# A change to a kernel

A Trainium2 kernel in Tile. Each change is traced through the code before it is run; then its result is given, and at the end why.

## The inputs

The reference program's inputs, by name, type and shape:

~~~text
x: float32 [8, 256, 256]
ctx_2048: float32 [8, 256, 512]
itok_Bx1_68_817: int32 [8, 1]
mask_BxS2_fk1: float32 [8, 256]
mask_BxS2_ik0: int32 [8, 256]
mask_BxS2_if0: int32 [8, 256]
L0_attn_wq_w: float32 [256, 256]
L0_attn_wk_w: float32 [256, 256]
L0_attn_wv_w: float32 [256, 256]
L0_attn_q_norm_w: float32 [256]
L0_attn_k_norm_w: float32 [256]
L0_attn_alpha_w: float32 [1, 16384]
L0_attn_theta_w: float32 [1, 16384]
L0_attn_eta_w: float32 [1, 16384]
L0_attn_mem_w0: float32 [512, 256]
L0_attn_mem_w1: float32 [256, 512]
L0_attn_mem_ln_w: float32 [256]
L0_xattn_W_src: float32 [512, 512]
L0_xattn_b_src: float32 [512]
L0_xattn_W_tgt: float32 [256, 256]
L0_xattn_b_tgt: float32 [256]
L0_xattn_W_out: float32 [256, 512]
L0_xattn_b_out: float32 [256]
L0_ffn_Wg: float32 [8, 256, 256]
L0_ffn_Wu: float32 [8, 256, 256]
L0_ffn_Wd: float32 [8, 256, 256]
L0_ffn_Wr: float32 [256, 8]
L0_ffn_temperature: float32 [1]
L1_attn_W_toP: float32 [256, 128]
L1_attn_W_U: float32 [256, 128, 4]
L1_attn_W_F: float32 [256, 128]
L1_attn_W_V: float32 [128, 4]
L1_attn_W_lam: float32 [128, 64]
L1_attn_B_mat: float32 [128, 64]
L1_attn_C_mat: float32 [64, 128]
L1_attn_W_fromP: float32 [128, 256]
L1_xattn_b: float32 [256]
L1_ffn_router_w: float32 [32, 256]
L1_ffn_router_bias: float32 [32]
L1_ffn_gate_w: float32 [32, 128, 256]
L1_ffn_up_w: float32 [32, 128, 256]
L1_ffn_down_w: float32 [32, 256, 128]
L1_ffn_sgate_w: float32 [512, 256]
L1_ffn_sup_w: float32 [512, 256]
L1_ffn_sdown_w: float32 [256, 512]
L2_attn_Wq: float32 [256, 256]
L2_attn_Wk: float32 [256, 256]
L2_attn_Wv: float32 [256, 256]
L2_attn_Wo: float32 [256, 256]
L2_attn_ln_w: float32 [256]
L2_attn_ln_b: float32 [256]
L2_xattn_b: float32 [1]
L2_ffn_w_gate: int32 [768, 256]
L2_ffn_w_up: int32 [768, 256]
L2_ffn_w_down: int32 [256, 768]
L3_attn_Wq: float32 [256, 256]
L3_attn_bq: float32 [256]
L3_attn_Wk: float32 [256, 256]
L3_attn_bk: float32 [256]
L3_attn_Wv: float32 [256, 256]
L3_attn_bv: float32 [256]
L3_attn_Wo: float32 [256, 256]
L3_attn_bo: float32 [256]
L3_attn_Wq_lsr: float32 [16, 16, 32]
L3_attn_Wk_lsr: float32 [16, 16, 32]
L3_xattn_W_in: float32 [256, 256]
L3_xattn_b_in: float32 [256]
L3_xattn_g_res: float32 [256]
L3_xattn_g_init: float32 [512]
L3_ffn_w1: float32 [256, 1024]
L3_ffn_b1: float32 [1024]
L3_ffn_w2: float32 [1024, 256]
L3_ffn_b2: float32 [256]
~~~

## The kernel

This version passes the check below. Parts that the changes do not touch are left out, as marked.

~~~python
import math
from contextlib import ExitStack
import numpy as np
import concourse.bass as bass
import concourse.tile as tile
from concourse import mybir
from concourse._compat import with_exitstack
from concourse.masks import make_identity
F32 = mybir.dt.float32
I32 = mybir.dt.int32
BF16 = mybir.dt.bfloat16
AF = mybir.ActivationFunctionType
ALU = mybir.AluOpType
AX = mybir.AxisListType
PSUM = bass.MemoryType.PSUM
P = 128
B, S, D = 8, 256, 256
N = B * S
NT = N // P
# ... lines 20 to 26 left out
def k_of(ap, k):
    return ap.rearrange("p (k n) -> p k n", k=k)
class Decoder:
    def __init__(self, ctx, tc, dram, out):
        self.tc, self.nc, self.dram, self.out = tc, tc.nc, dram, out
        nc = self.nc
        pool = lambda name, bufs, **kw: ctx.enter_context(tc.tile_pool(name=name, bufs=bufs, **kw))
        self.const = pool("const", 1)
        self.res = pool("res", 1)
# ... lines 36 to 41 stand in the diff
            nc.sync.dma_start(xb, dram["x"][b].rearrange("(h p) d -> p h d", p=P))
            self.x.append(xb)
        self.xn = self.res.tile([P, NT, D], F32, tag="xn", name="xn")
        self.xnT = self.res.tile([P, 2, N], F32, tag="xnT", name="xnT")
        self.ident = self.const.tile([P, P], F32, tag="ident", name="ident")
        make_identity(nc, self.ident)
        self.ones = self.filled("ones", [P, P], 1.0)
        self.eps5 = self.filled("eps5", [P, 1], 1e-5)
        self.eps6 = self.filled("eps6", [P, 1], 1e-6)
# ... lines 51 to 53 left out
        self.tri = self.const.tile([P, 3, P], BF16, tag="tri", name="tri")
        nc.gpsimd.tensor_copy(self.tri[:, 0, :], self.ident)
        nc.gpsimd.tensor_copy(self.tri[:, 1:3, :].rearrange("p a s -> p (a s)"), self.cst[:, C_CAUSAL : C_CAUSAL + S])
    def filled(self, name, shape, value):
        t = self.const.tile(shape, F32, tag=name, name=name)
        self.nc.vector.memset(t, value)
        return t
    def weights(self, src, dtype=F32):
        n = src.shape[1]
        t = self.ring.tile([P, SLOT], dtype, tag="w", name="w")
        self.nc.sync.dma_start(t[:, :n], src)
        return t
    def slot(self):
        return self.ring.tile([P, SLOT], F32, tag="w", name="w")
    def row(self, name, pool, dtype=F32):
        shape = [P, self.dram[name].shape[1]]
        t = pool.tile(shape, dtype, tag=f"row_{name}", name=f"row_{name}", bufs=1)
        self.nc.scalar.dma_start(t, self.dram[name].to_broadcast(shape))
        return t
    def plain(self, name, pool):
        src = self.dram[name]
# ... lines 75 to 96 stand in the diff
            self.nc.vector.tensor_copy(dst, src)
        else:
            self.nc.scalar.copy(dst, src)
    def transposed(self, dst, srcs):
        for g in range(0, len(srcs), 4):
# ... lines 102 to 108 stand in the diff
        self.nc.vector.reciprocal(dst, dst)
    def tile_of(self, t):
        return self.x[t // 2][:, t % 2, :]
    def moments(self):
        nc = self.nc
        stats = self.small.tile([P, NT, 6], F32, tag="stats", name="stats", bufs=1)
        mv = self.small.tile([P, NT, 2], F32, tag="mv", name="mv", bufs=1)
        rstd = self.small.tile([P, NT], F32, tag="rstd", name="rstd", bufs=1)
        for t in range(NT):
            nc.vector.bn_stats(stats[:, t, :], self.tile_of(t))
            nc.vector.bn_aggr(mv[:, t, :], stats[:, t, :])
        self.rsqrt(rstd, mv[:, :, 1], 1.0, self.eps5)
        return mv, rstd
    def centred(self, dst, src, mv, rstd, t):
        self.nc.vector.tensor_scalar(
            dst, src, mv[:, t, 0:1], rstd[:, t : t + 1], op0=ALU.subtract, op1=ALU.mult
        )
    def norm(self, transpose=True):
        mv, rstd = self.moments()
        for t in range(NT):
            self.centred(self.xn[:, t, :], self.tile_of(t), mv, rstd, t)
        if transpose:
            self.transpose_xn()
    def transpose_xn(self):
        for k in range(2):
            for g in range(4):
                self.transposed(
                    self.xnT[:, k, g * 512 : (g + 1) * 512],
                    [self.xn[:, 4 * g + i, k * P : (k + 1) * P] for i in range(4)],
                )
    def add_to_x(self, b, h, value):
        xt = self.x[b] if h is None else self.x[b][:, h, :]
        self.nc.vector.tensor_tensor(xt, xt, value, ALU.add)
    def wides(self, pool, name, bufs, dh, ones=()):
        R = 32 if dh == 16 else 64
        out = []
        for i in range(bufs):
            t = pool.tile([P, 2, 512 // R, R], F32, tag=f"{name}{i}", name=f"{name}{i}", bufs=1)
            self.nc.gpsimd.memset(t, 0.0)
            for c in ones:
# ... lines 149 to 263 stand in the diff
        for t in range(NT):
            nc.vector.max(v8[:, t, :], s[:, t, :])
        seg, above, same, count = (pool.tile([P, NT, e], F32, tag=f"tk{i}", name=f"tk{i}") for i in range(4))
        nc.vector.memset(seg, 1.0)
        nc.vector.memset(seg[:, :, 0:1], 0.0)
        least = v8[:, :, k - 1 : k].to_broadcast([P, NT, e])
        nc.vector.tensor_tensor(above, s, least, ALU.is_gt)
        nc.vector.tensor_tensor(same, s, least, ALU.is_equal)
        room = pool.tile([P, NT], F32, tag="room", name="room")
        nc.vector.tensor_reduce(room, above, axis=AX.X, op=ALU.add)
        nc.vector.tensor_scalar(room, room, -1.0, float(k), op0=ALU.mult, op1=ALU.add)
        flat = lambda a: a.rearrange("p t e -> p (t e)")
        nc.vector.tensor_tensor_scan(flat(count), flat(seg), flat(same), 0.0, op0=ALU.mult, op1=ALU.add)
        nc.vector.tensor_tensor(count, count, room.unsqueeze(2).to_broadcast([P, NT, e]), ALU.is_le)
        nc.vector.tensor_tensor(same, same, count, ALU.mult)
        nc.vector.tensor_tensor(above, above, same, ALU.add)
        return above
    def normalise(self, pool, w, least):
        nc = self.nc
        e = w.shape[2]
        total = pool.tile([P, NT], F32, tag="total", name="total")
        nc.vector.tensor_reduce(total, w, axis=AX.X, op=ALU.add)
        nc.vector.tensor_scalar_max(total, total, least)
        nc.vector.reciprocal(total, total)
        nc.vector.tensor_tensor(w, w, total.unsqueeze(2).to_broadcast([P, NT, e]), ALU.mult)
    def by_expert(self, pool, w):
        e = w.shape[2]
        wT = pool.tile([e, N], F32, tag="wT", name="wT")
        for g in range(4):
            ps = self.ps_t.tile([P, 512], F32, tag="tp", name="tp")
            for i in range(4):
                self.nc.tensor.transpose(ps[:e, i * P : (i + 1) * P], w[:, 4 * g + i, :], self.ident)
            self.evac(wT[:, g * 512 : (g + 1) * 512], ps[:e, :])
        return wT
    def experts(self, pool, units, wT):
        nc = self.nc
        for blk in range(4):
            cols = bass.ts(blk, 512)
            acc = self.ps_a.tile([P, 4, D], F32, tag="acc", name="acc")
# ... lines 303 to 321 left out
    def l0_attn(self):
        nc, tc, dram = self.nc, self.tc, self.dram
# ... lines 324 to 327 left out
        with tc.tile_pool(name="l0a", bufs=1) as one, tc.tile_pool(name="l0a2", bufs=2) as two:
# ... lines 329 to 352 left out
            sums = self.bank(2, 3, B, 2)
# ... lines 354 to 373 left out
            for c in range(4):
                at = lambda a: a[:, c // 2, c % 2 : c % 2 + 1]
                kv = two.tile([P, 4, 512], F32, tag="kv", name="kv")
# ... lines 377 to 383 left out
                for i in range(4):
                    ps = self.bank(512)
# ... lines 386 to 393 left out
                kT = one.tile([P, 2, 512], F32, tag="kT", name="kT")
# ... lines 395 to 400 left out
                for i in range(4):
                    ps = self.bank(512)
# ... lines 403 to 447 left out
                dw1 = self.ps_a.tile([P, 4, D], F32, tag="acc", name="acc")
# ... lines 449 to 452 left out
                for i in range(4):
                    ps = self.bank(512)
# ... lines 455 to 459 left out
                sq = self.small.tile([P, 4], F32, tag="sq", name="sq")
# ... lines 461 to 484 left out
            for blk in range(4):
                q = two.tile([P, 4, 512], F32, tag="kv", name="q")[:, :, :D]
                ss = self.small.tile([P, 4], F32, tag="ss", name="ss")
                for i in range(4):
                    t = 4 * blk + i
                    ps = self.bank(D)
# ... lines 491 to 498 left out
                qT = one.tile([P, 2, 512], F32, tag="kT", name="qT")
                for k in range(2):
                    self.transposed(qT[:, k, :], [q[:, i, k * P : (k + 1) * P] for i in range(4)])
                hT = one.tile([P, 4, 512], F32, tag="hT", name="hT")
                for j in range(4):
                    ps = self.bank(512)
                    self.mm(ps, *[(w0T[:, k, j * P : (j + 1) * P], qT[:, k, :]) for k in range(2)])
                    nc.scalar.activation(hT[:, j, :], ps, AF.Silu)
                r = self.small.tile([P, 4], F32, tag="r", name="r")
                ys = [self.bank(2, D) for _ in range(2)]
# ... lines 509 to 518 left out
                nc.gpsimd.tensor_tensor(z, z, q, ALU.add)
                for j in range(2):
                    self.add_to_x(2 * blk + j, None, z[:, 2 * j : 2 * j + 2, :])
    def l0_xattn(self, pool):
        nc, dram = self.nc, self.dram
        self.norm()
        wsrc = k_of(self.weights(dram["l0x_wsrc"]), 4)
        w = self.weights(dram["l0x_w"])
        wtgt, wout = k_of(w[:, :512], 2), k_of(w[:, 512:1536], 4)
        bsrc, btgt, bout = (self.row(f"l0x_b{n}", pool) for n in ("src", "tgt", "out"))
        mcol = self.plain("l0x_mask", pool)
        gone = pool.tile([P, NT], F32, tag="gone", name="gone", bufs=1)
        nc.vector.tensor_scalar(gone, mcol, 0.0, -BIG, op0=ALU.is_equal, op1=ALU.mult)
        qs = self.wides(pool, "q", 2, 32, [32])
        ks = self.wides(pool, "k", 2, 32, [33])
        vs = self.wides(pool, "v", 2, 32, [32])
# ... lines 535 to 570 stand in the diff
        E = 8
        self.norm()
        wr = k_of(self.plain("l0f_wr", pool), 2)
        temp = self.row("l0f_temp", pool)
        nc.vector.reciprocal(temp, temp)
        lg = self.bank(NT, E)
        for t in range(NT):
            self.mm(lg[:, t, :], *[(self.xnT[:, k, t * P : (t + 1) * P], wr[:, k, :]) for k in range(2)])
        new = lambda tag: pool.tile([P, NT, E], F32, tag=tag, name=tag, bufs=1)
# ... lines 580 to 585 left out
        nc.vector.tensor_scalar(inh, inh, GOLDEN_CENTER, None, op0=ALU.subtract)
        nc.vector.tensor_scalar_mul(dist, inh, -1.0)
        nc.vector.tensor_tensor(dist, dist, inh, ALU.max)
        nc.scalar.activation(w, dist, AF.Exp, scale=-1.0 / 0.1)
        nc.scalar.activation(fb, dist, AF.Exp, scale=-1.0 / 0.3)
        nc.vector.tensor_tensor(w, w, zone, ALU.mult)
        none = pool.tile([P, NT], F32, tag="none", name="none")
        nc.vector.tensor_reduce(none, w, axis=AX.X, op=ALU.add)
# ... lines 594 to 597 left out
        noneb = none.unsqueeze(2).to_broadcast([P, NT, E])
        nc.vector.tensor_tensor(fb, fb, w, ALU.subtract)
        nc.vector.tensor_tensor(fb, fb, noneb, ALU.mult)
        nc.vector.tensor_tensor(w, w, fb, ALU.add)
        self.normalise(pool, w, 1e-8)
        wT = self.by_expert(pool, w)
        for e0 in range(0, E, 2):
            units = []
            for e in (e0, e0 + 1):
                t = self.weights(dram["l0f_w"][e])
                gate, up, down = (k_of(t[:, 512 * i : 512 * (i + 1)], 2) for i in range(3))
                for i in range(2):
                    cols = slice(i * P, (i + 1) * P)
                    units.append((gate[:, :, cols], up[:, :, cols], down[:, i, :], e))
            self.experts(pool, units, wT)
    def l1_attn(self, pool):
        nc, dram = self.nc, self.dram
# ... lines 615 to 622 left out
        for k in range(2):
            nc.vector.tensor_tensor(wu[:, k], wu[:, k], wv, ALU.mult)
            nc.vector.tensor_reduce(weff[:, k, :], wu[:, k], axis=AX.X, op=ALU.add)
        nc.vector.tensor_tensor(weff, weff, wp, ALU.add)
        for blk in range(4):
            xT = self.xnT[:, :, blk * 512 : (blk + 1) * 512]
            pt, pf = self.bank(512), self.bank(512)
            self.mm(pt, *[(weff[:, k, :], xT[:, k, :]) for k in range(2)])
            self.mm(pf, *[(wf[:, k, :], xT[:, k, :]) for k in range(2)])
            tT = pool.tile([P, 512], F32, tag="tT", name="tT")
            fT = pool.tile([P, 512], F32, tag="fT", name="fT")
            nc.vector.tensor_copy(tT, pt)
            nc.scalar.activation(fT, pf, AF.Sigmoid)
            pl = self.bank(2, S)
            for j in range(2):
                js, cols = slice(64 * j, 64 * j + 64), slice(j * S, (j + 1) * S)
                self.mm(pl[js, 0, :], (wlam, fT[:, cols]))
                self.mm(pl[js, 1, :], (bmat, tT[:, cols]))
# ... lines 641 to 643 left out
            nc.vector.tensor_tensor_scan(st, lam, pl[:, 1, :], 0.0, op0=ALU.mult, op1=ALU.add)
            for j in range(2):
                js, cols = slice(64 * j, 64 * j + 64), slice(j * S, (j + 1) * S)
                pc = self.bank(S)
                self.mm(pc, (cmat[js, :], st[js, :]))
                nc.vector.tensor_tensor(tT[:, cols], tT[:, cols], pc, ALU.add)
            for j in range(2):
                po = self.bank(2, D)
                for t in range(2):
                    self.mm(po[:, t, :], (tT[:, j * S + t * P : j * S + (t + 1) * P], wfrom))
                self.add_to_x(2 * blk + j, None, po)
    def memory(self, pool, dh, mask, scale):
        nc, dram = self.nc, self.dram
        R = 32 if dh == 16 else 64
        mv, rstd = self.moments()
# ... lines 659 to 678 stand in the diff
        nc, dram = self.nc, self.dram
        bias = pool.tile([B, S], F32, tag="bias", name="bias", bufs=1)
        nc.scalar.dma_start(bias, dram["l1x_b"].to_broadcast([B, S]))
        lens_i = pool.tile([B, 1], I32, tag="lens_i", name="lens_i", bufs=1)
        nc.scalar.dma_start(lens_i, dram["l1x_len"])
        lens = pool.tile([B, 1], F32, tag="lens", name="lens", bufs=1)
        nc.vector.tensor_copy(lens, lens_i)
        mask = pool.tile([B, S], F32, tag="mask", name="mask", bufs=1)
        nc.vector.tensor_scalar(
            mask, self.cst[:B, C_IOTA : C_IOTA + S], lens, -1.0e12, op0=ALU.is_ge, op1=ALU.mult
        )
        nc.vector.tensor_tensor(mask, mask, bias, ALU.add)
        self.memory(pool, 16, mask, 0.25)
    def l1_ffn(self, pool):
        nc, dram = self.nc, self.dram
        E = 32
        self.norm()
        wr = k_of(self.plain("l1f_wr", pool), 2)
        br = self.plain("l1f_br", pool)
        lg = self.bank(NT, E)
        for t in range(NT):
            self.mm(
                lg[:, t, :], *[(self.xnT[:, k, t * P : (t + 1) * P], wr[:, k, :]) for k in range(2)],
                (self.ones[:1, :], br),
            )
        w = pool.tile([P, NT, E], F32, tag="rw", name="rw", bufs=1)
        mx = pool.tile([P, NT], F32, tag="none", name="none")
        nc.vector.tensor_reduce(mx, lg, axis=AX.X, op=ALU.max)
        nc.vector.tensor_tensor(w, lg, mx.unsqueeze(2).to_broadcast([P, NT, E]), ALU.subtract)
        nc.scalar.activation(w, w, AF.Exp)
# ... lines 709 to 713 left out
        for g in range(6):
            units = []
            for i in range(3):
                t = self.weights(dram["l1f_w"][3 * g + i])
                for j in range(2):
                    e = 6 * g + 2 * i + j
                    at = lambda n: t[:, 768 * j + 256 * n : 768 * j + 256 * (n + 1)]
                    units.append((k_of(at(0), 2), k_of(at(1), 2), at(2), e if e < E else None))
            self.experts(pool, units, wT)
    def quantised(self, pool, dst, src, largest, smallest, magic):
        nc = self.nc
        nb = src.shape[1]
        s = self.small.tile([P, nb], F32, tag="qs", name="qs")
        r = self.small.tile([P, nb], F32, tag="qr", name="qr")
        nc.vector.tensor_reduce(s, src, axis=AX.X, op=ALU.max, apply_absolute_value=True)
        nc.vector.tensor_scalar_mul(s, s, 1.0 / largest)
        nc.vector.reciprocal(r, s)
        wide = lambda a: a.unsqueeze(2).to_broadcast([P, nb, P])
# ... lines 732 to 743 left out
    def one_head(self, pool, qkT, v, scale):
        nc = self.nc
        ps = self.bank(2, S)
# ... lines 747 to 749 left out
        nc.vector.tensor_reduce(nm, ps, axis=AX.X, op=ALU.max)
# ... lines 751 to 761 left out
        po = self.bank(2, D)
# ... lines 763 to 766 left out
        nc.vector.tensor_tensor(o, po, den.unsqueeze(2).to_broadcast([P, 2, D]), ALU.mult)
        return o
    def l2_attn(self, pool):
        nc, dram = self.nc, self.dram
# ... lines 771 to 773 left out
        rnd, wT = self.slot(), self.slot()
# ... lines 775 to 784 left out
        wk = k_of(wT, 2)
        for b in range(B):
            xb = self.xn[:, 2 * b : 2 * b + 2, :]
            xblk = xb.rearrange("p t (n i) -> p (t n) i", i=P)
            self.e4m3(pool, xblk, xblk)
            stats = self.small.tile([P, 2, 6], F32, tag="fst", name="fst")
            mv = self.small.tile([P, 2, 2], F32, tag="fmv", name="fmv")
            rstd = self.small.tile([P, 2], F32, tag="frs", name="frs")
            for t in range(2):
                nc.vector.bn_stats(stats[:, t, :], xb[:, t, :])
                nc.vector.bn_aggr(mv[:, t, :], stats[:, t, :])
            self.rsqrt(rstd, mv[:, :, 1], 1.0, self.eps5)
            for t in range(2):
                nc.vector.tensor_scalar(
                    xb[:, t, :], xb[:, t, :], mv[:, t, 0:1], rstd[:, t : t + 1], op0=ALU.subtract, op1=ALU.mult
                )
# ... lines 801 to 807 stand in the diff
                ts = slice(t * P, (t + 1) * P)
                pqk, pv = self.bank(2, 2, P), self.bank(D)
                self.mm(pqk.rearrange("p w h i -> p (w h i)"), *[(xT[:, k, ts], wk[:, k, :512]) for k in range(2)])
                self.mm(pv, *[(xT[:, k, ts], wk[:, k, 512:768]) for k in range(2)])
                self.evac(v[:, t, :], pv)
                turn = lambda c: self.cst[:, c + t * P : c + (t + 1) * P].unsqueeze(1).to_broadcast([P, 4, P])
                four = lambda a: a.rearrange("p w h i -> p (w h) i")
                a = pool.tile([P, 2, 2, P], F32, tag="ra", name="ra")
                s = pool.tile([P, 2, 2, P], F32, tag="rs", name="rs")
                nc.vector.tensor_tensor(four(a), four(pqk), turn(C_COS), ALU.mult)
                nc.vector.tensor_tensor(four(s), four(pqk), turn(C_SIN), ALU.mult)
                nc.gpsimd.tensor_tensor(a[:, :, 0, :], a[:, :, 0, :], s[:, :, 1, :], ALU.subtract)
                nc.gpsimd.tensor_tensor(a[:, :, 1, :], a[:, :, 1, :], s[:, :, 0, :], ALU.add)
                self.e5m2(pool, four(a), four(a))
                tp = self.ps_t.tile([P, 4, P], F32, tag="tp", name="tp")
                for i in range(4):
                    nc.tensor.transpose(tp[:, i, :], a[:, i // 2, i % 2, :], self.ident)
                self.evac(qkT[:, :, ts], tp)
# ... lines 826 to 832 stand in the diff
            self.add_to_x(b, None, po)
    def l2_xattn(self, pool):
        nc, dram = self.nc, self.dram
        bias = pool.tile([B, 1], F32, tag="bias", name="bias", bufs=1)
        nc.scalar.dma_start(bias, dram["l2x_b"].to_broadcast([B, 1]))
        mi = pool.tile([B, S], I32, tag="mi", name="mi", bufs=1)
        nc.scalar.dma_start(mi, dram["mask_i"])
        mask = pool.tile([B, S], F32, tag="mask", name="mask", bufs=1)
        nc.vector.tensor_scalar(mask, mi, 1.0, BIG, op0=ALU.subtract, op1=ALU.mult)
        nc.vector.tensor_scalar(mask, mask, bias, None, op0=ALU.add)
        self.memory(pool, 32, mask, 32.0**-0.5)
    def l2_ffn(self, pool):
        nc, dram = self.nc, self.dram
        self.norm()
        parts = []
        for i in range(3):
            raw = self.weights(dram["l2f_w"][i], I32)
            w = self.slot()
            nc.vector.tensor_scalar_mul(w[:, :1536], raw[:, :1536], 1.0 / 127.0)
            parts.append(w[:, :1536])
        gate, up, down = k_of(parts[0], 2), k_of(parts[1], 2), k_of(parts[2], 6)
        units = []
        for i in range(6):
            cols = slice(i * P, (i + 1) * P)
            units.append((gate[:, :, cols], up[:, :, cols], down[:, i, :], None))
        self.experts(pool, units, None)
    def l3_attn(self, pool):
        nc, dram = self.nc, self.dram
        self.norm()
        w = self.weights(dram["l3a_w"])
        wq, wo = k_of(w[:, :512], 2), k_of(w[:, 512:1024], 2)
        wqv = k_of(w[:, 1024:2048], 2)
        wk = k_of(self.weights(dram["l3a_wk"])[:, :1024], 2)
        lsr = self.plain("l3a_lsr", pool)
        bq, bkw = self.plain("l3a_bq", pool), self.plain("l3a_bkw", pool)
        bv, bo = self.row("l3a_bv", pool), self.row("l3a_bo", pool)
        bqv = pool.tile([P, 512], F32, tag="bqv", name="bqv", bufs=1)
        nc.gpsimd.tensor_copy(bqv[:, D:], bv)
        nc.vector.tensor_tensor(
            bkw, bkw, self.cst[:, C_ONE17 : C_ONE17 + 1].to_broadcast([P, 4]), ALU.add
# ... lines 873 to 880 stand in the diff
        heads = self.cst[:, C_HEADS : C_HEADS + P].unsqueeze(1).to_broadcast([P, 2, P])
        nc.vector.tensor_tensor(a, pa, heads, ALU.mult)
        nc.vector.tensor_copy(wide_bq, bq.unsqueeze(2).to_broadcast([P, 2, P]))
        for f in range(2):
            for i in range(2):
                self.mm(pw[:, i, f, :], (wq[:, f, i * P : (i + 1) * P], a[:, f, :]))
            self.mm(pb[:, f, :], (wide_bq[:, f, :], a[:, f, :]))
        nc.vector.tensor_copy(wqv[:, :, :D], pw.rearrange("p i f n -> p i (f n)"))
        nc.vector.tensor_copy(bqv[:, :D], pb.rearrange("p f n -> p (f n)"))
        qs = self.wides(pool, "q", 2, 16, [16])
        vs = self.wides(pool, "v", 2, 16, [16])
        two = lambda r: r.unsqueeze(1).to_broadcast([P, 2, D])
        split = lambda r: r.rearrange("p (h d) -> p h d", d=16).unsqueeze(1).to_broadcast([P, 2, 16, 16])
# ... lines 894 to 922 stand in the diff
        ctx_sb = []
        for b in range(B):
            c = pool.tile([P, 2, 512], F32, tag=f"ctx{b}", name=f"ctx{b}", bufs=1)
            nc.gpsimd.dma_start(c, dram["ctx"][b].rearrange("(h p) d -> p h d", p=P))
            ctx_sb.append(c)
        self.norm(transpose=False)
        w = self.weights(dram["l3x_w"])
        win = k_of(w[:, :512], 2)
# ... lines 931 to 940 left out
        ss = pool.tile([P, 2, NT], F32, tag="ss", name="ss", bufs=1)
# ... lines 942 to 949 left out
        li = pool.tile([B, S], I32, tag="li", name="li", bufs=1)
        nc.scalar.dma_start(li, dram["patch_lens"])
        lf = pool.tile([B, S], F32, tag="lf", name="lf", bufs=1)
        end = pool.tile([B, S], F32, tag="end", name="end", bufs=1)
        one = pool.tile([P, S], F32, tag="one", name="one", bufs=1)
# ... lines 955 to 957 left out
        nc.vector.tensor_scalar(lf, end, 0.0, float(S), op0=ALU.is_lt, op1=ALU.mult)
# ... lines 959 to 966 left out
        for b in range(B):
# ... lines 968 to 991 left out
            po = self.bank(2, D)
            for t in range(2):
                ts = slice(t * P, (t + 1) * P)
                at = b * S + t * P
# ... lines 996 to 1000 left out
    def l3_ffn(self, pool):
        nc, dram = self.nc, self.dram
# ... lines 1003 to 1007 left out
        for blk in range(4):
            hT = pool.tile([P, 8, 512], F32, tag="fh", name="fh")
            for i in range(8):
                ps = self.bank(512)
                self.mm(ps, *[(w1[:, k, i * P : (i + 1) * P], self.xnT[:, k, bass.ts(blk, 512)]) for k in range(2)])
                nc.scalar.activation(hT[:, i, :], ps, AF.Relu, bias=b1[:, i : i + 1])
            for j in range(2):
                po = self.bank(2, D)
# ... lines 1016 to 1025 left out
    def run(self):
# ... lines 1027 to 1032 left out
        ):
            name = layer.__name__
            with self.banks(tc, name, name in ("l0_xattn", "l1_xattn", "l2_xattn", "l3_attn")):
                with tc.tile_pool(name=name, bufs=2) as pool:
# ... lines 1037 to 1041 left out
def pk(a):
    n = a.shape[1]
    return a.reshape(-1, P, n).transpose(1, 0, 2).reshape(P, -1)
def consts():
# ... lines 1046 to 1052 left out
    lag = np.arange(S)[None, :] - np.arange(S)[:, None]
    c[:, C_DECAY : C_DECAY + 2 * S] = pk(np.where(lag >= 0, a ** np.maximum(lag, 0), 0.0).astype(np.float32))
    above = np.where(np.arange(P)[None, :] > np.arange(P)[:, None], -BIG, 0.0)
# ... lines 1056 to 1062 left out
def laid_out(i):
    cat = lambda *parts: np.concatenate(parts, axis=1)
    T = lambda a: np.swapaxes(a, -1, -2)
    ctx = i["ctx_2048"]
    ctxT = ctx.reshape(N, 512).T
    kw, vw = {}, {}
    for dh, R in ((16, 32), (32, 64)):
# ... lines 1070 to 1078 left out
    wk = np.zeros((D, 16, 32), np.float32)
# ... lines 1080 to 1082 left out
    wqv = cat(np.zeros((D, D), np.float32), i["L3_attn_Wv"].T)
    lsr = cat(*(i[f"L3_attn_{n}_lsr"].transpose(2, 0, 1).reshape(32, D) for n in ("Wq", "Wk")))
    cols = lambda *vs: np.concatenate([v.reshape(-1, P).T for v in vs], axis=1)
    rows = lambda *vs: np.concatenate(vs)[None, :]
# ... lines 1087 to 1157 left out
    dram = {
        k[3:]: nc.dram_tensor(k, a.shape, mybir.dt.from_np(a.dtype), kind="ExternalInput").ap()
        for k, a in arrays.items()
    }
# ... lines 1162 to 1166 left out
~~~

## The check

Each version is built for the chip and then run in the instruction-level simulator with its race detector on. The run must end, and the outputs must be finite and agree with the reference within bounds. A version can fail by a data race, a semaphore race, a deadlock, NaN or inf, wrong values, a read of memory that it has not written, or a refusal by the build. The simulator fills memory that was never written with NaN and refuses most reads of bytes that still belong to an earlier tile. Tile gives a tile its slot at its first write; tiles of one tag take their slots in the order in which the code first writes them, while other ready work may be reordered; a deadlock over slots is found when the kernel is built.

## Change 1, to the kernel above

~~~diff
--- before.py
+++ after.py
@@ -36,6 +36,7 @@
         self.ring = pool("ring", RING)
         self.small = pool("small", 3)
         self.flip = 0
+        self.pinned = False
         self.x = []
         for b in range(B):
             xb = self.res.tile([P, 2, D], F32, tag=f"x{b}", name=f"x{b}")
@@ -75,22 +76,23 @@
         t = pool.tile(list(src.shape), F32, tag=f"in_{name}", name=f"in_{name}", bufs=1)
         self.nc.scalar.dma_start(t, src)
         return t
-    def banks(self, tc, name, pairs):
+    def banks(self, tc, name, heads):
         ctx = ExitStack()
         pool = lambda n, bufs: ctx.enter_context(tc.tile_pool(name=f"{name}_{n}", bufs=bufs, space=PSUM))
-        self.ps_t = pool("t", 2)
-        self.ps_m = pool("m", 2 if pairs else 4)
-        self.ps_a = pool("a", 2 if pairs else 1)
+        self.ps_t = pool("t", 1 if heads else 2)
+        self.ps_m = pool("m", 6 if heads else 4)
+        self.ps_a = pool("a", 1)
         return ctx
-    def pair(self, *shape):
-        return self.ps_m.tile([P, *shape], F32, tag="pair", name="pair")
     def turned(self, *shape):
         return self.ps_t.tile([P, *shape], F32, tag="tp", name="tp")
     def bank(self, *shape):
         return self.ps_m.tile([P, *shape], F32, tag="mm", name="mm")
     def mm(self, out, *pairs):
         for i, (lhsT, rhs) in enumerate(pairs):
-            self.nc.tensor.matmul(out, lhsT=lhsT, rhs=rhs, start=i == 0, stop=i == len(pairs) - 1)
+            self.pe(self.nc.tensor.matmul(out, lhsT=lhsT, rhs=rhs, start=i == 0, stop=i == len(pairs) - 1))
+    def pe(self, ins):
+        if self.pinned:
+            self.tc.keep_in_program_order(ins)
     def evac(self, dst, src):
         self.flip ^= 1
         if self.flip:
@@ -102,7 +104,7 @@
             part = srcs[g : g + 4]
             ps = self.ps_t.tile([P, 512], F32, tag="tp", name="tp")
             for i, src in enumerate(part):
-                self.nc.tensor.transpose(ps[:, i * P : (i + 1) * P], src, self.ident)
+                self.pe(self.nc.tensor.transpose(ps[:, i * P : (i + 1) * P], src, self.ident))
             self.evac(dst[:, g * P : (g + len(part)) * P], ps[:, : len(part) * P])
     def rsqrt(self, dst, src, scale, eps):
         self.nc.scalar.activation(dst, src, AF.Sqrt, bias=eps, scale=scale)
@@ -149,115 +151,150 @@
                 self.nc.gpsimd.memset(t[:, :, :, c], 1.0)
             out.append(t)
         return out
-    def spread(self, pool, wide, tag):
+    def group(self, dst, wide, g):
         flat = wide.rearrange("p t h r -> p t (h r)")
-        out = pool.tile([P, 4, S], F32, tag=tag, name=tag)
-        self.transposed(
-            out.rearrange("p g s -> p (g s)"),
-            [flat[:, t, g * P : (g + 1) * P] for g in range(4) for t in range(2)],
-        )
-        return out
+        ps = self.turned(S)
+        for t in range(2):
+            self.pe(self.nc.tensor.transpose(ps[:, t * P : (t + 1) * P], flat[:, t, g * P : (g + 1) * P], self.ident))
+        self.nc.scalar.copy(dst, ps)
     def attend(self, pool, nh, dh, prepare, finish, scale=1.0, causal=False):
         nc = self.nc
         R = 32 if dh == 16 else 64
         hp = P // R
-        live = {}
-        def rows(h, n):
-            return slice(R * (h % hp), R * (h % hp) + n), h // hp
-        def masked(ps, i, at, which):
-            out = ps[:, i, :].rearrange("p (x s) -> p x s", s=P)[:, 0 : at // P + 1 : at // P, :]
+        halves = hp == 4
+        lag = 10 if halves else 5
+        total = B * nh
+        n3 = 384 if causal else 512
+        todo = {}
+        at = lambda slot, fn: todo.setdefault(slot, []).append(fn)
+        state, banks, ps, live_p, sums = {}, {}, {}, {}, {}
+        qTs = {}
+        def rows(n, k):
+            h = n % nh
+            return slice(R * (h % hp), R * (h % hp) + k), h // hp
+        def masked(bank, cols, which):
+            out = bank.rearrange("p (x s) -> p x s", s=P)[:, 0 : cols // P + 1 : cols // P, :]
             mask = self.tri[:, which : which + 1, :].to_broadcast([P, 2, P])
-            nc.tensor.matmul(out, lhsT=self.tri[:, 0, :], rhs=mask, start=False, stop=True)
-        def peak(b, u):
-            q, kT, v, qT = live[b]
-            ps = self.pair(2, 512)
+            self.pe(nc.tensor.matmul(out, lhsT=self.tri[:, 0, :], rhs=mask, start=False, stop=True))
+        def score(n, t):
+            if not 0 <= n < total:
+                return
+            q, kT, v = state[n // nh]
+            if t == 0:
+                ps[n] = self.bank(512)
+            r, g = rows(n, dh + 1)
+            w = P if causal and t == 0 else S
+            self.pe(nc.tensor.matmul(
+                ps[n][:, S * t : S * t + w], lhsT=qTs[n // hp][r, t * P : (t + 1) * P], rhs=kT[r, g, :w],
+                start=t == 0 or not causal, stop=not causal,
+            ))
+        def peak(n):
+            if not 0 <= n < total:
+                return
+            q = state[n // nh][0]
+            to = q[:, :, n % nh, dh + 1]
+            bank = ps.pop(n)
+            if causal:
+                masked(bank, 384, 1)
+                for t, cols in ((0, slice(0, P)), (1, slice(S, 512))):
+                    nc.vector.tensor_reduce(to[:, t : t + 1], bank[:, cols], axis=AX.X, op=ALU.max, negate=True)
+            else:
+                nc.vector.tensor_reduce(
+                    to, bank.rearrange("p (t s) -> p t s", t=2), axis=AX.X, op=ALU.max, negate=True
+                )
+        def weigh(m, k):
+            if not 0 <= m < total:
+                return
+            q, kT, v = state[m // nh]
+            if k == 0:
+                ps[m, 1] = self.bank(512)
+            r, g = rows(m, dh + 2)
+            w = n3 - 256 if k else 256
+            self.pe(nc.tensor.matmul(
+                ps[m, 1][:, 256 * k : 256 * k + w], lhsT=kT[r, g, k * P : (k + 1) * P],
+                rhs=qTs[m // hp][r, S - w :], start=k == 0 or not causal, stop=not causal,
+            ))
+        def exponentials(m):
+            if not 0 <= m < total:
+                return
+            bank = ps.pop((m, 1))
+            if causal:
+                masked(bank, 256, 2)
+            p = pool.tile([P, n3], F32, tag="p", name="p", bufs=8 if halves else 5)
+            nc.scalar.activation(p, bank[:, :n3], AF.Exp, scale=scale)
+            live_p[m] = p
+        def blend(G):
+            v = state[G * hp // nh][2]
+            acc = self.ps_a.tile([P, S], F32, tag="acc", name="acc")
+            for k in range(2):
+                w = n3 - 256 if k else 256
+                for i in range(hp):
+                    r, g = rows(G * hp + i, R)
+                    self.pe(nc.tensor.matmul(
+                        acc[r, S - w :], lhsT=v[:, k, (G * hp + i) % nh, :],
+                        rhs=live_p[G * hp + i][:, 256 * k : 256 * k + w], start=k == 0, stop=k == 1,
+                    ))
+            for i in range(hp):
+                del live_p[G * hp + i]
+            oT = pool.tile([P, S], F32, tag="oT4", name="oT4")
+            nc.vector.tensor_copy(oT, acc)
+            sums[G] = oT
+        def divide(G):
+            b, g = G * hp // nh, G % 4
+            oT = sums.pop(G)
+            if g == 0:
+                sums["o", b] = pool.tile([P, 2, D], F32, tag="o", name="o")
+            o = sums["o", b]
+            pt = self.turned(2, hp, R)
+            flat = pt.rearrange("p t h r -> p t (h r)")
             for t in range(2):
-                n = P if causal and t == 0 else S
-                for i in range(2):
-                    r, g = rows(2 * u + i, dh + 1)
-                    nc.tensor.matmul(
-                        ps[:, i, S * t : S * t + n], lhsT=qT[r, g, t * P : (t + 1) * P], rhs=kT[r, g, :n],
-                        start=t == 0 or not causal, stop=not causal,
-                    )
-            to = q[:, :, 2 * u : 2 * u + 2, dh + 1].rearrange("p t h -> p h t")
-            if not causal:
-                nc.vector.tensor_reduce(
-                    to, ps.rearrange("p i (t s) -> p i t s", t=2), axis=AX.X, op=ALU.max, negate=True
+                self.pe(nc.tensor.transpose(flat[:, t, :], oT[:, t * P : (t + 1) * P], self.ident))
+            rden = self.small.tile([P, 2, hp], F32, tag="rden", name="rden")
+            nc.vector.reciprocal(rden, pt[:, :, :, dh])
+            for t in range(2):
+                nc.vector.tensor_tensor(
+                    o[:, t, g * hp * dh : (g + 1) * hp * dh].rearrange("p (h d) -> p h d", d=dh),
+                    pt[:, t, :, :dh], rden[:, t, :].unsqueeze(2).to_broadcast([P, hp, dh]), ALU.mult,
                 )
-                return
-            for i in range(2):
-                masked(ps, i, 384, 1)
-            for t, cols in ((0, slice(0, P)), (1, slice(S, 512))):
-                nc.vector.tensor_reduce(to[:, :, t], ps[:, :, cols], axis=AX.X, op=ALU.max, negate=True)
-        def weigh(b, u):
-            q, kT, v, qT, at = live[b]
-            n = 384 if causal else 512
-            ps = self.pair(2, 512)
-            for k in range(2):
-                cols = slice(256, n) if k else slice(0, 256)
-                for i in range(2):
-                    r, g = rows(2 * u + i, dh + 2)
-                    nc.tensor.matmul(
-                        ps[:, i, cols], lhsT=kT[r, g, k * P : (k + 1) * P], rhs=qT[r, g, S - (n - 256 if k else 256) :],
-                        start=k == 0 or not causal, stop=not causal,
-                    )
-            if causal:
-                for i in range(2):
-                    masked(ps, i, 256, 2)
-            p = pool.tile([P, 2, n], F32, tag="p", name="p", bufs=3)
-            nc.scalar.activation(p, ps[:, :, :n], AF.Exp, scale=scale)
-            g0 = rows(2 * u, 0)[1]
-            if g0 % 2 == 0 and (2 * u) % hp == 0:
-                at["po"] = self.ps_a.tile([P, 2, S], F32, tag="acc", name="acc")
-            for k in range(2):
-                cols = slice(256, n) if k else slice(0, 256)
-                for i in range(2):
-                    h = 2 * u + i
-                    r, g = rows(h, R)
-                    nc.tensor.matmul(
-                        at["po"][r, g % 2, S - (n - 256 if k else 256) :], lhsT=v[:, k, h, :], rhs=p[:, i, cols],
-                        start=k == 0, stop=k == 1,
-                    )
-            if g0 % 2 == 1 and (2 * u + 2) % hp == 0:
-                self.evac(at["oT"][:, g0 - 1 : g0 + 1, :], at["po"])
-        def divide(b):
-            oT = live[b][4]["oT"]
-            o = pool.tile([P, 2, D], F32, tag="o", name="o")
-            rden = self.small.tile([P, 2, nh], F32, tag="rden", name="rden")
-            for t in range(2):
-                pt = self.ps_t.tile([P, nh, R], F32, tag="tp", name="tp")
-                flat = pt.rearrange("p h r -> p (h r)")
-                for g in range(4):
-                    nc.tensor.transpose(flat[:, g * P : (g + 1) * P], oT[:, g, t * P : (t + 1) * P], self.ident)
-                nc.vector.reciprocal(rden[:, t, :], pt[:, :, dh])
-                nc.vector.tensor_tensor(
-                    o[:, t, :].rearrange("p (h d) -> p h d", h=nh), pt[:, :, :dh],
-                    rden[:, t, :].unsqueeze(2).to_broadcast([P, nh, dh]), ALU.mult,
-                )
-            return o
-        for b in range(B + 1):
-            if b < B:
-                q, kT, v = prepare(b)
-                live[b] = (q, kT, v, self.spread(pool, q, "qT"))
-            if b > 0:
-                q, kT, v, _ = live[b - 1]
-                oT = pool.tile([P, 4, S], F32, tag="oT4", name="oT4", bufs=1)
-                live[b - 1] = (q, kT, v, self.spread(pool, q, "qT2"), {"oT": oT})
-            for u in range(nh // 2):
-                if b > 0:
-                    weigh(b - 1, u)
-                if b < B:
-                    peak(b, u)
-            if b > 0:
-                finish(b - 1, divide(b - 1))
-                del live[b - 1]
-    def features(self, pool, o, tag):
-        oT = pool.tile([P, 2, S], F32, tag=tag, name=tag)
+            if g == 3:
+                finish(b, sums.pop(("o", b)), lambda wait, fn: at(now[0] + wait, fn))
+        def turn(G, second):
+            q = state[G * hp // nh][0]
+            if not second:
+                qTs[G] = pool.tile([P, S], F32, tag="qT", name="qT", bufs=8)
+            self.group(qTs[G], q, G % 4)
+        def ready(b, value):
+            state[b] = value
+        for b in range(B):
+            for before, fn in prepare(b):
+                at(b * nh - before, lambda b=b, fn=fn: ready(b, fn()))
+        for G in range(total // hp):
+            z = G * hp
+            early, later, mix, split = (5, 6, 6, 11) if halves else (2, 3, 3, 5)
+            at(z - early, lambda G=G: turn(G, False))
+            at(z + later, lambda G=G: turn(G, True))
+            at(z + lag + mix, lambda G=G: blend(G))
+            at(z + lag + split, lambda G=G: divide(G))
+        self.pinned = True
+        now = [min(todo)]
+        while todo or now[0] <= total + lag + 1:
+            n = now[0]
+            m = n - lag
+            if halves:
+                score(n, 0), weigh(m, 0), score(n - 1, 1), weigh(m - 1, 1)
+                peak(n - 1), exponentials(m - 1)
+            else:
+                score(n, 0), weigh(m, 0), score(n, 1), weigh(m, 1)
+                peak(n), exponentials(m)
+            for fn in todo.pop(n, ()):
+                fn()
+            now[0] += 1
+        self.pinned = False
+    def features(self, oT, o):
         self.transposed(
             oT.rearrange("p k s -> p (k s)"),
             [o[:, t, k * P : (k + 1) * P] for k in range(2) for t in range(2)],
         )
-        return oT
     def top_k(self, pool, s, e, k):
         nc = self.nc
         v8 = pool.tile([P, NT, 8], F32, tag="v8", name="v8")
@@ -535,36 +572,48 @@
         two = lambda a: a.unsqueeze(1).to_broadcast([P, 2, a.shape[1]])
         heads = lambda a: a.rearrange("p (h d) -> p h d", d=32)
         def prepare(b):
-            cT = pool.tile([P, 4, S], F32, tag="cT", name="cT")
-            nc.gpsimd.dma_start(cT, k_of(dram["ctxT"], 4)[:, :, b * S : (b + 1) * S])
             q, k, v = qs[b % 2], ks[b % 2], vs[b % 2]
-            kv, pq = self.pair(2, 512), self.turned(2, D)
-            for t in range(2):
-                at = b * S + t * P
-                self.mm(pq[:, t, :], *[(self.xnT[:, i, at : at + P], wtgt[:, i, :]) for i in range(2)])
-                self.mm(kv[:, t, :], *[(cT[:, i, t * P : (t + 1) * P], wsrc[:, i, :]) for i in range(4)])
             sq = pool.tile([P, 2, D], F32, tag="sq", name="sq", bufs=1)
             skv = pool.tile([P, 2, 512], F32, tag="skv", name="skv", bufs=1)
-            nc.vector.tensor_tensor(sq, pq, two(btgt), ALU.add)
-            nc.vector.tensor_tensor(skv, kv, two(bsrc), ALU.add)
-            for t in range(2):
+            kT = pool.tile([P, 4, S], F32, tag="kT", name="kT")
+            cT = pool.tile([P, 4, S], F32, tag="cT", name="cT")
+            def load():
+                nc.gpsimd.dma_start(cT, k_of(dram["ctxT"], 4)[:, :, b * S : (b + 1) * S])
+                nc.gpsimd.tensor_tensor(self.x[b], self.x[b], two(bout), ALU.add)
+            def project(t):
                 m = slice(2 * b + t, 2 * b + t + 1)
-                for dst, src in ((q, sq[:, t, :]), (k, skv[:, t, :D]), (v, skv[:, t, D:])):
+                at = b * S + t * P
+                kv = self.bank(512)
+                self.mm(kv, *[(cT[:, i, t * P : (t + 1) * P], wsrc[:, i, :]) for i in range(4)])
+                nc.vector.tensor_tensor(skv[:, t, :], kv, bsrc, ALU.add)
+                for dst, src in ((k, skv[:, t, :D]), (v, skv[:, t, D:])):
                     nc.gpsimd.tensor_scalar_mul(dst[:, t, :, :32], heads(src), mcol[:, m])
                 nc.gpsimd.tensor_copy(k[:, t, :, 32], gone[:, m].to_broadcast([P, 8]))
-            nc.gpsimd.tensor_tensor(self.x[b], self.x[b], two(bout), ALU.add)
-            return q, self.spread(pool, k, "kT"), v
-        def finish(b, o):
+                pq = self.bank(D)
+                self.mm(pq, *[(self.xnT[:, i, at : at + P], wtgt[:, i, :]) for i in range(2)])
+                nc.vector.tensor_tensor(sq[:, t, :], pq, btgt, ALU.add)
+                nc.gpsimd.tensor_scalar_mul(q[:, t, :, :32], heads(sq[:, t, :]), mcol[:, m])
+            def turn(g):
+                self.group(kT[:, g, :], k, g)
+                return q, kT, v
+            return [
+                (11, load), (9, lambda: project(0)), (8, lambda: project(1)),
+                (6, lambda: turn(0)), (5, lambda: turn(1)), (4, lambda: turn(2)), (3, lambda: turn(3)),
+            ]
+        def finish(b, o, later):
             xT = self.xnT[:, :, b * S : (b + 1) * S]
-            oT = self.features(pool, o, "oT")
-            po = self.turned(2, D)
-            for t in range(2):
-                ts = slice(t * P, (t + 1) * P)
-                self.mm(
-                    po[:, t, :], *[(xT[:, k, ts], wout[:, k, :]) for k in range(2)],
-                    *[(oT[:, k, ts], wout[:, 2 + k, :]) for k in range(2)],
-                )
-            self.add_to_x(b, None, po)
+            oT = pool.tile([P, 2, S], F32, tag="oT", name="oT")
+            def out():
+                po = self.bank(2, D)
+                for t in range(2):
+                    ts = slice(t * P, (t + 1) * P)
+                    self.mm(
+                        po[:, t, :], *[(xT[:, k, ts], wout[:, k, :]) for k in range(2)],
+                        *[(oT[:, k, ts], wout[:, 2 + k, :]) for k in range(2)],
+                    )
+                self.add_to_x(b, None, po)
+            later(2, lambda: self.features(oT, o))
+            later(3, out)
         self.attend(pool, 8, 32, prepare, finish, 1.0 / math.sqrt(32))
     def l0_ffn(self, pool):
         nc, dram = self.nc, self.dram
@@ -659,20 +708,24 @@
         nc.vector.tensor_scalar_mul(rstd, rstd, scale)
         qs = self.wides(pool, "q", 2, dh, [dh])
         def prepare(b):
-            kT = pool.tile([P, 4, S], F32, tag="kT", name="kT")
-            nc.sync.dma_start(kT, k_of(dram[f"ctxK{dh}"], 4)[:, :, b * S : (b + 1) * S])
-            for j in range(P // R):
-                at = R * j + dh
-                nc.sync.dma_start(kT[at : at + 1], mask[b : b + 1].unsqueeze(1).to_broadcast([1, 4, S]))
-            v = pool.tile([P, 2, 256 // dh, R], F32, tag="v", name="v")
-            nc.sync.dma_start(v, dram[f"ctxV{dh}"][b].rearrange("(t p) (h r) -> p t h r", p=P, r=R))
             q = qs[b % 2]
-            for t in range(2):
-                self.centred(
-                    q[:, t, :, :dh], self.x[b][:, t, :].rearrange("p (h d) -> p h d", d=dh), mv, rstd, 2 * b + t
-                )
-            return q, kT, v
-        def finish(b, o):
+            def start():
+                kT = pool.tile([P, 4, S], F32, tag="kT", name="kT")
+                nc.sync.dma_start(kT, k_of(dram[f"ctxK{dh}"], 4)[:, :, b * S : (b + 1) * S])
+                for j in range(P // R):
+                    at = R * j + dh
+                    nc.sync.dma_start(kT[at : at + 1], mask[b : b + 1].unsqueeze(1).to_broadcast([1, 4, S]))
+                v = pool.tile([P, 2, 256 // dh, R], F32, tag="v", name="v")
+                nc.sync.dma_start(v, dram[f"ctxV{dh}"][b].rearrange("(t p) (h r) -> p t h r", p=P, r=R))
+                for t in range(2):
+                    xt = self.x[b][:, t, :].rearrange("p (h d) -> p h d", d=dh)
+                    c = slice(2 * b + t, 2 * b + t + 1)
+                    nc.gpsimd.tensor_scalar(
+                        q[:, t, :, :dh], xt, mv[:, 2 * b + t, 0:1], rstd[:, c], op0=ALU.subtract, op1=ALU.mult
+                    )
+                return q, kT, v
+            return [(14 if dh == 16 else 7, start)]
+        def finish(b, o, later):
             nc.gpsimd.tensor_tensor(self.x[b], self.x[b], o, ALU.add)
         self.attend(pool, 256 // dh, dh, prepare, finish)
     def l1_xattn(self, pool):
@@ -801,7 +854,8 @@
             nc.gpsimd.tensor_tensor(xb, xb, lnw.unsqueeze(1).to_broadcast([P, 2, D]), ALU.mult)
             nc.gpsimd.tensor_tensor(xb, xb, lnb.unsqueeze(1).to_broadcast([P, 2, D]), ALU.add)
             self.e4m3(pool, xblk, xblk)
-            xT = self.features(pool, xb, "xT")
+            xT = pool.tile([P, 2, S], F32, tag="xT", name="xT")
+            self.features(xT, xb)
             v = pool.tile([P, 2, D], F32, tag="v", name="v")
             qkT = pool.tile([P, 4, S], F32, tag="qkT", name="qkT")
             for t in range(2):
@@ -826,7 +880,8 @@
             o = self.one_head(pool, qkT, v, 1.0 / 16.0)
             oblk = o.rearrange("p t (n i) -> p (t n) i", i=P)
             self.e4m3(pool, oblk, oblk)
-            oT = self.features(pool, o, "oT")
+            oT = pool.tile([P, 2, S], F32, tag="oT", name="oT")
+            self.features(oT, o)
             po = self.bank(2, D)
             for t in range(2):
                 self.mm(po[:, t, :], *[(oT[:, k, t * P : (t + 1) * P], wk[:, k, 768:]) for k in range(2)])
@@ -873,8 +928,8 @@
         )
         a = pool.tile([P, 2, P], F32, tag="a", name="a", bufs=1)
         wide_bq = pool.tile([P, 2, P], F32, tag="wide_bq", name="wide_bq", bufs=1)
-        pa, pb = self.turned(2, P), self.turned(2, P)
-        pw = self.pair(2, 2, P)
+        pa, pb = self.bank(2, P), self.bank(2, P)
+        pw = self.bank(2, 2, P)
         for f in range(2):
             fs = slice(f * P, (f + 1) * P)
             self.mm(pa[:, f, :], (lsr[:, fs], lsr[:, D + f * P : D + (f + 1) * P]))
@@ -894,29 +949,38 @@
         def prepare(b):
             xT = self.xnT[:, :, b * S : (b + 1) * S]
             q, v = qs[b % 2], vs[b % 2]
-            qv = self.pair(2, 512)
-            for t in range(2):
-                self.mm(qv[:, t, :], *[(xT[:, k, t * P : (t + 1) * P], wqv[:, k, :]) for k in range(2)])
-            for dst, at in ((q, 0), (v, D)):
+            kT = pool.tile([P, 4, S], F32, tag="kT", name="kT")
+            def project(t):
+                qv = self.bank(512)
+                self.mm(qv, *[(xT[:, k, t * P : (t + 1) * P], wqv[:, k, :]) for k in range(2)])
+                for dst, c in ((q, 0), (v, D)):
+                    nc.vector.tensor_tensor(
+                        dst[:, t, :, :16], qv[:, c : c + D].rearrange("p (h d) -> p h d", d=16),
+                        bqv[:, c : c + D].rearrange("p (h d) -> p h d", d=16), ALU.add,
+                    )
+            def keys(j):
+                pk = self.bank(2, S)
+                for i in range(2):
+                    g = 2 * j + i
+                    self.mm(pk[:, i, :], *[(wk[:, k, g * P : (g + 1) * P], xT[:, k, :]) for k in range(2)])
+                for i in range(2):
+                    g = 2 * j + i
+                    nc.scalar.activation(kT[:, g, :], pk[:, i, :], AF.Identity, bias=bkw[:, g : g + 1])
+                if j == 0:
+                    nc.gpsimd.tensor_tensor(self.x[b], self.x[b], two(bo), ALU.add)
+                return q, kT, v
+            return [
+                (15, lambda: project(0)), (13, lambda: project(1)), (11, lambda: keys(0)), (9, lambda: keys(1))
+            ]
+        def finish(b, o, later):
+            oT = pool.tile([P, 2, S], F32, tag="oT", name="oT")
+            def out():
+                po = self.bank(2, D)
                 for t in range(2):
-                    nc.vector.tensor_tensor(
-                        dst[:, t, :, :16], qv[:, t, at : at + D].rearrange("p (h d) -> p h d", d=16),
-                        bqv[:, at : at + D].rearrange("p (h d) -> p h d", d=16), ALU.add,
-                    )
-            kT = pool.tile([P, 4, S], F32, tag="kT", name="kT")
-            pk = self.pair(4, S)
-            for g in range(4):
-                self.mm(pk[:, g, :], *[(wk[:, k, g * P : (g + 1) * P], xT[:, k, :]) for k in range(2)])
-            for g in range(4):
-                nc.scalar.activation(kT[:, g, :], pk[:, g, :], AF.Identity, bias=bkw[:, g : g + 1])
-            nc.gpsimd.tensor_tensor(self.x[b], self.x[b], two(bo), ALU.add)
-            return q, kT, v
-        def finish(b, o):
-            oT = self.features(pool, o, "oT")
-            po = self.turned(2, D)
-            for t in range(2):
-                self.mm(po[:, t, :], *[(oT[:, k, t * P : (t + 1) * P], wo[:, k, :]) for k in range(2)])
-            self.add_to_x(b, None, po)
+                    self.mm(po[:, t, :], *[(oT[:, k, t * P : (t + 1) * P], wo[:, k, :]) for k in range(2)])
+                self.add_to_x(b, None, po)
+            later(2, lambda: self.features(oT, o))
+            later(4, out)
         self.attend(pool, 16, 16, prepare, finish, 1.0 / math.sqrt(32.0), causal=True)
     def l3_xattn(self, pool):
         nc, dram = self.nc, self.dram
~~~

### Trace

1. The hunks in order.
 - `__init__`: adds `self.pinned`.
 - `banks`: the head layers get `t` 1, `m` 6, `a` 1. `pair` is removed. `mm` goes through `pe`.
 - `pe`: calls `keep_in_program_order` while pinned.
 - `transposed`: its transposes also go through `pe`.
 - `spread` becomes `group`: one `tp` tile and one ScalarE copy.
 - `attend`: rewritten as a slot timetable. Tags are `mm`, `tp`, `acc`, `p`, `qT`, `oT4`, `o`, `rden`.
 - `features`: takes its destination.
 - `l0_xattn`, `memory`, `l3_attn`: `prepare` returns (before, function) pairs, touching `qs`, `ks`, `vs`, `kT`, `cT`, `sq`, `skv`.
 - `l2_attn`: allocates `xT` and `oT` itself.
 - `l3_attn` setup: `pa`, `pb`, `pw` come from `bank`.

2. PSUM space. Head layers use 1 + 6 + 1 = 8 banks. `acc` is `[P, S]` fp32, 1 KiB, so one bank. `bank(512)` is 2 KiB, one bank. Other layers have at most 2 + 4 + a two-bank `acc` `[P, 4, D]` = 8. This fits. `pw = self.bank(2, 2, P)` is 2 KiB, and `pa`, `pb` are 1 KiB each, so three of six.

3. SBUF. The old `qT` and `qT2` held 2 × 4 KiB each; the new `qT` holds 8 × 1 KiB. `p` goes from 3 × 4 KiB to 5 × 2 KiB in the non-causal dh=32 layers, and from 3 × 3 KiB to 8 × 1.5 KiB in `l3_attn`. Growth is small or negative.

4. Timetable constants. For dh=32: R=64, hp=2, `halves` false, lag=5, nh=8. For dh=16: hp=4, lag=10, nh=16. Does the slot loop terminate? `now = [min(todo)]`, and late entries go to `now[0] + wait` with wait at least 2, so no key is ever behind the counter. The loop ends.

5. `p` slots. With dh=32, `blend(G)` runs at z+8, after `exponentials(z+3)`; heads z to z+3 are live, 4 of 5. With dh=16 it runs at z+16, after `exponentials(z+5)`, so 6 of 8. `p` closes.

6. `qT` slots. dh=16: from z-5 until `weigh(z+3, 1)` at z+14, about 5 groups of 4 slots, below 8. dh=32: from z-2 to z+6, at most 5. The second turn (z+6 or z+3) follows the group's last peak (z+4 or z+1) and precedes its first weigh (z+10 or z+5). That order is right.

7. `oT4` and `o`. dh=16: blend at z+16, divide at z+21, next blends at z+20 and z+24, so two live of two. dh=32: divide(G) at 2G+10 was inserted before blend(G+1) in that slot. `o` for dh=32 in `l0_xattn` starts at 8b+10 and is read by `features` at 8b+18, where the next `o` begins; two live of two. These close.

8. `mm` banks. dh=16 keeps at most two score and two weigh banks open, plus those of the functions. dh=32 closes both within the slot. Program order fits six when each function evacuates promptly.

9. `kT` in `l0_xattn`. `kT = pool.tile([P, 4, S], F32, tag="kT", name="kT")` has no `bufs`, and the layer pool is `tc.tile_pool(name=name, bufs=2)`. Does the life of `kT` fit two slots? The first write is `self.group(kT[:, g, :], k, g)` from `(6, lambda: turn(0))`, at slot 8b-6: batches 0, 1, 2 give slots -6, 2, 10. The last read of batch 0 is by `weigh(7, 0)` and `weigh(7, 1)`, through `lhsT=kT[r, g, ...]`, at n = 7+5 = 12. Batch 2 therefore wants a third slot at 10, while batch 0 is read until 12. Batch 1 holds the other slot until 20.

10. Does that only delay, or does it lock?
 - At slot 10, `turn(0)` of batch 2 transposes into the sole `tp` tile. Its `nc.scalar.copy(dst, ps)` cannot write until `kT` of batch 0 is released, and `tp` stays held until that copy reads it.
 - In the same slot comes `turn(6, False)` (z=12, z-2=10), which calls `self.turned(S)` and needs `tp` again. At slot 11, `turn(1)` of batch 2 needs it too.
 - Those transposes go through `self.pe`, with `self.pinned = True`, so TensorE must take them before the matmuls of `weigh(7, ...)` at slot 12.
 - The cycle: transpose of `turn(6, False)` waits for the `tp` slot; `tp` waits for the copy; the copy waits for `kT` of batch 0; that waits for `weigh(7, ...)`; that is held behind the transpose.

 ScalarE reordering cannot help, since the copy itself lacks a destination. With `t` 1 there is no other `tp` slot. The body of `keep_in_program_order` is not printed; its name and use give the TensorE edge assumed here.

11. The same count for the other layers. In `l3_attn`, `kT` is written from 16b-11 and read until 16b+26, while batch b+2 starts at 16b+21. There the held tiles are `pk` banks, at most two beside four score and weigh banks, so six can just suffice. In `memory`, the late writers of `kT` are DMAs that hold no PSUM; at 16b+18 they wait for 16b+26, before the scores at 16b+32. These delay only.

12. The fixed buffers `qs`, `ks`, `vs`, two each. Is one overwritten before its last read? In `l0_xattn`, `project(0)` of batch 2 is at 16-9 = 7 and writes `vs[0]` and `qs[0]`. `blend(0)`, at slot 8, still reads `vs[0]` for batch 0, and `turn(3, True)`, at slot 9, still reads `qs[0]`. Program order itself puts the overwrite first, so Tile orders the readers after it: batch 0 would be blended with batch 2's values.

 In `memory`, `start` of batch b+2 is at 16b+18, the slot of the last group's second turn (16b+12+6). It was inserted earlier, so it overwrites `q` first; dh=32 meets the same tie at 8b+9. In `l3_attn`, `project(0)` at 16b+17 precedes that turn and the last blend at 16b+28. These give finite wrong values, if the kernel could be scheduled.

13. Operands. GpSimd's new `tensor_scalar` takes SBUF only. The ScalarE copy and VectorE reductions read PSUM with one PSUM input each. In `divide`, `pt` is PSUM and `rden` is SBUF. Score and weigh operands share the partition range `r`. Nothing illegal shows. The Trainium skill's PSUM page has a second `first_mm` clear an open group in its bank and quadrant; with `start=t == 0 or not causal` each non-causal matmul is its own finished group, so nothing is lost.

14. Weighing. Two faults stand: the slot cycle of steps 9 and 10, and the overwritten `q` and `v` of step 12. The wrong values are certain on any schedule that runs, but the cycle is met first, since slot deadlocks are found while the kernel is built. It follows from 2 slots for `kT`, 1 for `tp` and pinned TensorE order. The forecast is a deadlock in `l0_xattn` at slot 10; if the pinning were weaker than its name, wrong values would follow instead.

Verdict before the run: it deadlocks (chance of passing: 3 in 100).

### Result

The version deadlocked.

~~~text
DeadlockException: Deadlock detected!
Tile w_4453 (needed by I-4454, InstDMACopy from kernel.py::65) is waiting for a slot of tag 'w' (without tag= or offset=, a tile's tag is its name) of pool 'ring' (bufs=7); all of that tag's slots are held by w_1774, w_1776, w_3907, w_3909, w_4179, w_4181, w_4451.
Tile cT_1829 (needed by I-2629, InstDMACopy from kernel.py::581) is waiting for a slot of tag 'cT' (without tag= or offset=, a tile's tag is its name) of pool 'l0_xattn' (bufs=2); all of that tag's slots are held by cT_1821, cT_1825.
Tile tp_2092 (needed by I-2093, InstMatmult from kernel.py::251) is waiting for a slot of tag 'tp' (without tag= or offset=, a tile's tag is its name) of pool 'l0_xattn_t' (bufs=1); all of that tag's slots are held by tp_2087.
Tile kT_1816 (needed by I-2090, InstTensorCopy from kernel.py::159) is waiting for a slot of tag 'kT' (without tag= or offset=, a tile's tag is its name) of pool 'l0_xattn' (bufs=2); all of that tag's slots are held by kT_1808, kT_1812.
If the tiles on a line above must be live at the same time, raise bufs= for their tag or give some of them another tag.
  line 1227, in kernel: with tile.TileContext(nc) as tc:
~~~

## Trying a fix

Steps 9 and 10: I-2090 wants a third slot for kT_1816 while kT_1808 and kT_1812 hold both, and tp_2087 blocks tp_2092. This repair supplies that slot; pinning stays. Step 12's early overwrites of `q` and `v` need third buffers or a later `start`.

~~~diff
--- before.py
+++ after.py
@@ -567,14 +567,14 @@
         gone = pool.tile([P, NT], F32, tag="gone", name="gone", bufs=1)
         nc.vector.tensor_scalar(gone, mcol, 0.0, -BIG, op0=ALU.is_equal, op1=ALU.mult)
-        qs = self.wides(pool, "q", 2, 32, [32])
+        qs = self.wides(pool, "q", 3, 32, [32])
         ks = self.wides(pool, "k", 2, 32, [33])
-        vs = self.wides(pool, "v", 2, 32, [32])
+        vs = self.wides(pool, "v", 3, 32, [32])
         two = lambda a: a.unsqueeze(1).to_broadcast([P, 2, a.shape[1]])
         heads = lambda a: a.rearrange("p (h d) -> p h d", d=32)
         def prepare(b):
-            q, k, v = qs[b % 2], ks[b % 2], vs[b % 2]
+            q, k, v = qs[b % 3], ks[b % 2], vs[b % 3]
             sq = pool.tile([P, 2, D], F32, tag="sq", name="sq", bufs=1)
             skv = pool.tile([P, 2, 512], F32, tag="skv", name="skv", bufs=1)
-            kT = pool.tile([P, 4, S], F32, tag="kT", name="kT")
+            kT = pool.tile([P, 4, S], F32, tag="kT", name="kT", bufs=3)
             cT = pool.tile([P, 4, S], F32, tag="cT", name="cT")
             def load():
@@ -725,5 +725,5 @@
                     )
                 return q, kT, v
-            return [(14 if dh == 16 else 7, start)]
+            return [(13 if dh == 16 else 6, start)]
         def finish(b, o, later):
             nc.gpsimd.tensor_tensor(self.x[b], self.x[b], o, ALU.add)
@@ -943,12 +943,12 @@
         nc.vector.tensor_copy(wqv[:, :, :D], pw.rearrange("p i f n -> p i (f n)"))
         nc.vector.tensor_copy(bqv[:, :D], pb.rearrange("p f n -> p (f n)"))
-        qs = self.wides(pool, "q", 2, 16, [16])
-        vs = self.wides(pool, "v", 2, 16, [16])
+        qs = self.wides(pool, "q", 3, 16, [16])
+        vs = self.wides(pool, "v", 3, 16, [16])
         two = lambda r: r.unsqueeze(1).to_broadcast([P, 2, D])
         split = lambda r: r.rearrange("p (h d) -> p h d", d=16).unsqueeze(1).to_broadcast([P, 2, 16, 16])
         def prepare(b):
             xT = self.xnT[:, :, b * S : (b + 1) * S]
-            q, v = qs[b % 2], vs[b % 2]
-            kT = pool.tile([P, 4, S], F32, tag="kT", name="kT")
+            q, v = qs[b % 3], vs[b % 3]
+            kT = pool.tile([P, 4, S], F32, tag="kT", name="kT", bufs=3)
             def project(t):
                 qv = self.bank(512)
~~~

In `l0_xattn` the next use of a `kT` slot moves to 8b+18, past 8b+12, and `q` and `v` are rewritten at 8b+15, past 8b+14. In `l3_attn` it is 16b+33 against 16b+28. `start` now follows the last turn by one slot. The added 12 KiB bring `l0_xattn` back to about the SBUF it used before the change. A pass is likely; a hidden fault in the timetable remains the main risk. Chance of passing: 77 in 100.

The patched version passed the check.

The run confirms that the program builds, passes the race detector and gives right values; it was not run on a chip. The patch cures the slot cycle and the early overwrites. It gives up one slot of lead for `start` and some SBUF. A third `kT` slot is not the only repair: with the four `turn` calls at 8b-4 to 8b-1, batch 2 would first write `kT` in slot 12 after `weigh(7, 1)`, and by the same count two slots would do; that was not run. `kT` and `v` in `memory` keep two slots, so those loads may wait. The one run covers all hunks together and proves none alone.

## Why change 1 failed

The deciding rule, from the code and the message, is that a tag needs as many slots as tiles live at once in the pinned order when a writer that waits for a slot holds another slot that a pinned instruction needs before the freeing read. Before the change, iteration b ran `prepare(b)` and weighed batch b-1, so two `kT` tiles sufficed, and TensorE was not pinned.

On a chip. The build stops while the instructions are being ordered, so no program exists and nothing reaches a chip.

The trace in hindsight. The forecast of a deadlock in `l0_xattn` at slot 10 was right. Steps 9 and 10 decided it. One detail of step 10 is incomplete: "transpose of `turn(6, False)` waits for the `tp` slot" names a later waiter and misses the first. Slot 10 runs `turn(0)` of batch 2, then `divide(0)`, `blend(1)` and `turn(6, False)`; I-2093 is the transpose in `divide`.

Step 10 assumed the TensorE edge, because the body of `keep_in_program_order` is not printed; the result fits it. Step 12's overwritten `q` and `v` stand by the code, but no run showed them alone. The patched version lacks them: in `l0_xattn` batch 3 writes at slot 15, after `turn(3, True)` at 9 and the last blend at 14. `l3_attn` gets three of each, and `memory` keeps two `q` with a later `start`. Step 11's case of two `kT` in `l3_attn` was not run to the end, since the patch gives that tag three.

To carry over. When a loop is turned into a slot timetable with a pinned engine order, compute for each rotated tag the slot of first write and of last read, and count the tiles live at once. If the count exceeds `bufs`, check whether the blocked writer holds another slot, in PSUM or SBUF, that a pinned instruction needs before the freeing read. Make the same count for fixed buffers picked by `b % 2`, where an early write gives wrong values in place of a wait.
